# A change to a kernel

A Trainium2 kernel in Tile for eight cores. Each change is traced through the code before it is run; then its result is given, and at the end why.

## The inputs

From the reference program:

~~~python
kernel_name = 'mk_metaformer_d1_conv_nhwc256_r4_46091d'
~~~

The reference program's inputs, by name, type and shape, before any split over the cores:

~~~text
x: bfloat16 [16, 56, 56, 64]
L0_conv_W_qkv: bfloat16 [64, 192]
L0_conv_W_proj: bfloat16 [64, 64]
L0_conv_b_proj: bfloat16 [64]
L0_conv_W_k: bfloat16 [64, 64]
L0_conv_W_gt: bfloat16 [64, 64]
L0_ffn_gate_w: bfloat16 [64, 8]
L0_ffn_gate_b: bfloat16 [8]
L0_ffn_w1: bfloat16 [8, 64, 256]
L0_ffn_b1: bfloat16 [8, 256]
L0_ffn_w2: bfloat16 [8, 256, 64]
L0_ffn_b2: bfloat16 [8, 64]
~~~

## The kernel

This version passes the check below. Parts that the changes do not touch are left out, as marked.

~~~python
import numpy as np
import concourse.bass as bass
import concourse.tile as tile
from concourse import mybir
from concourse.kernels.custom_comms.mesh import tile_mesh_allgather_device
DT = mybir.dt
F32, BF16, F16, U32 = DT.float32, DT.bfloat16, DT.float16, DT.uint32
A = mybir.AluOpType
AF = mybir.ActivationFunctionType
AX = mybir.AxisListType
GROUPS = [list(range(8))]
P, T, C = 112, 28, 64
N = P * T
KEEP = N // 2
H = KEEP // 2
NS = H // P
R = KEEP - int((1.0 - 0.3) * KEEP)
UNM = H - R
MN = H + UNM
MP = 1098
Q = 122
NQ = 9
TOPK = MN // 8
NH, HD = 8, 8
SCALE = HD ** -0.5
E, FF = 8, 256
# ... lines 27 to 33 stand in the diff
def input_shard_spec():
    return {"x": (("core_a", "core_b", "hbm"), None, None, None)}
def kernel(tc, ins, outs):
    nc = tc.nc
    V, S, G, PE, SY = nc.vector, nc.scalar, nc.gpsimd, nc.tensor, nc.sync
    out = outs[0]
    def dbg(name, ap):
        if DBG is not None and name in DBG:
            SY.dma_start(out=DBG[name], in_=ap)
    def inline(name, arr):
        return nc.inline_tensor(np.ascontiguousarray(arr, dtype=np.float32), name=name)
    def mm(o, lhsT, rhs, start, stop, cols=None, **kw):
        n = rhs.shape[-1]
        for c0 in range(0, n, 512):
            c1 = min(n, c0 + 512)
            PE.matmul(o[:, c0:c1], lhsT, rhs[:, c0:c1], start=start, stop=stop, **kw)
    pid = SY.partition_id()
    with (
        tc.tile_pool(name="const", bufs=1) as cp,
        tc.tile_pool(name="keep", bufs=1) as kp,
        tc.tile_pool(name="dram", bufs=1, space=bass.MemoryType.DRAM) as dp,
        tc.tile_pool(name="psum", bufs=1, space=bass.MemoryType.PSUM) as pp,
    ):
        def u(n=512):
            return pp.tile([128, 512], F32, tag="u", name="u", bufs=3)
        def u16(dt=BF16):
# ... lines 60 to 68 stand in the diff
        tri = cp.tile([P, P], F32, name="tri")
        SY.dma_start(out=tri[:], in_=inline("c_tri", tri_np)[:])
        trit = cp.tile([P, P], F32, name="trit")
        SY.dma_start(out=trit[:], in_=inline("c_trit", tri_np.T)[:])
        ident = cp.tile([128, 128], F32, name="ident")
# ... lines 74 to 86 stand in the diff
        SY.dma_start(out=ind[:], in_=inline("c_ind", ind_np)[:])
        identh = cp.tile([128, 128], F16, name="identh")
        V.tensor_copy(out=identh[:], in_=ident[:])
        scn = cp.tile([P, NS], F32, name="scn")
        SY.dma_start(out=scn[:], in_=inline("c_srcid", np.arange(H).reshape(NS, P).T)[:])
        isdst = cp.tile([Q, NQ], F32, name="isdst")
        SY.dma_start(out=isdst[:], in_=inline("c_isdst", (np.arange(MP) < H).reshape(NQ, Q).T)[:])
        z0c = cp.tile([128, 1], F32, name="z0c")
        V.memset(z0c[:], Z0)
        pcol = cp.tile([Q, NQ], F32, name="pcol")
        SY.dma_start(out=pcol[:], in_=inline("c_pcol", np.arange(MP).reshape(NQ, Q).T)[:])
        first8 = cp.tile([P, E], F32, name="first8")
        SY.dma_start(out=first8[:], in_=inline("c_first8", 8.0 - np.arange(8))[:].partition_broadcast(P))
        onesf = cp.tile([128, 128], F32, name="onesf")
        V.memset(onesf[:], 1.0)
        onesb = cp.tile([128, 128], BF16, name="onesb")
# ... lines 103 to 105 left out
        eps5 = cp.tile([128, 1], F32, name="eps5")
        V.memset(eps5[:], 1e-5)
        eps30 = cp.tile([128, 1], F32, name="eps30")
        V.memset(eps30[:], 1e-30)
# ... lines 110 to 134 stand in the diff
        SY.dma_start(out=gb[:], in_=ins["L0_ffn_gate_b"][:].partition_broadcast(P))
        w1a = cp.tile([72, E, FF], BF16, name="w1a")
        V.memset(w1a[64:72, :, :], -1e30)
        SY.dma_start(out=w1a[0:64, :, :], in_=ins["L0_ffn_w1"].rearrange("e d f -> d e f"))
# ... lines 139 to 141 left out
        SY.dma_start(out=w2[:], in_=ins["L0_ffn_w2"].rearrange("e (h f) d -> f e h d", h=2))
        b2 = cp.tile([72, C], BF16, name="b2")
        SY.dma_start(out=b2[64:72, :], in_=ins["L0_ffn_b2"][:, :])
# ... lines 145 to 150 left out
        def layernorm(wp, src, eps, outp, tmp):
# ... lines 152 to 161 left out
            V.tensor_tensor(out=outp, in0=tmp, in1=bc_t(vs[:], C), op=A.mult)
            yield
        def split(src, hl):
            S.activation(hl[:, :, 0:C], src, AF.Copy)
# ... lines 166 to 173 stand in the diff
            xhl = wp.tile([P, T, 2 * C], BF16, tag="xhl", name="xhl")
            ms_ = wp.tile([P, C], F32, tag="msum", name="msum")
            V.tensor_reduce(out=ms_[:], in_=xf[:].rearrange("p t c -> p c t"), op=A.add, axis=AX.X)
            ps = u()
# ... lines 178 to 186 left out
            wrow = wp.tile([P, C], F32, tag="wrow", name="wrow")
            V.tensor_scalar(out=wrow[:], in0=ps[:P, 0:C], scalar1=SCALE, scalar2=None, op0=A.mult)
            V.tensor_tensor(out=tmp[:], in0=xf[:], in1=bc_c(wrow[:], T), op=A.mult)
            sc = wp.tile([P, T], F32, tag="sc", name="sc")
# ... lines 191 to 259 stand in the diff
                S.activation(rn[:, half, :], nps[:P, 0:NS], AF.Sqrt)
                V.reciprocal(out=rn[:, half, :], in_=rn[:, half, :])
                yield
            bps = w()
# ... lines 264 to 276 stand in the diff
                i8 = wp.tile([P, 8], U32, tag="i8", name="i8", bufs=2)
                V.max(out=m8[:], in_=sm[:])
                V.max_index(out=i8[:], in_max=m8[:], in_values=sm[:])
                G.tensor_copy(out=mcol[:, t:t + 1], in_=m8[:, 0:1])
# ... lines 281 to 283 left out
            md = dp.tile([H], F32, name=f"md{b}")
            SY.dma_start(out=md[:].rearrange("(t p) -> p t", p=P), in_=mcol[:])
            mrow = wp.tile([P, H], F32, tag="f1", name="mrow", bufs=2)
            SY.dma_start(out=mrow[:], in_=md[:].partition_broadcast(P))
# ... lines 288 to 300 stand in the diff
            mg = wp.tile([P, NS], F32, tag="mg", name="mg")
            V.tensor_scalar(out=mg[:], in0=r2[:], scalar1=float(R), scalar2=None, op0=A.is_lt)
            V.tensor_scalar(out=r2[:], in0=r2[:], scalar1=float(H - R), scalar2=None, op0=A.add)
            V.tensor_tensor(out=dcol[:], in0=dcol[:], in1=r2[:], op=A.subtract)
# ... lines 305 to 325 stand in the diff
            rc = wp.tile([Q, NQ], F32, tag="rc", name="rc")
# ... lines 327 to 378 stand in the diff
            sg = kp.tile([Q, NQ, NH], F32, name=f"sg{b}")
            V.tensor_scalar(out=sg[:], in0=sgp[:Q, 0:NQ * NH].rearrange("p (i h) -> p i h", h=NH), scalar1=0.0, scalar2=None, op0=A.max)
            S.activation(sg[:], sg[:], AF.Sqrt, bias=eps30[:Q])
# ... lines 382 to 405 stand in the diff
                yield
            tab = dp.tile([KEEP, 1], F32, name=f"tab{b}")
            tabv = tab[:].rearrange("(t p two) o -> p t two o", p=P, two=2)
            SY.dma_start(out=tabv[:, :, 0, 0], in_=dcol[:])
# ... lines 410 to 424 left out
        def logits(hd, wp):
            b, h = divmod(hd, NH)
            g, j = divmod(h, 4)
            d = st[b]
# ... lines 429 to 435 stand in the diff
                    ps = u()
                    PE.matmul(ps[:Q, 0:c1 - c0], d["qn"][g][rows, i * Q:i * Q + Q], d["kc"][g][rows, c0:c1], start=True, stop=True, tile_position=(32 * j, 0))
                    S.activation(z[:, c0:c1], ps[:Q, 0:c1 - c0], AF.Copy)
                yield
# ... lines 440 to 458 stand in the diff
            t_ = wp.tile([Q, NQ], F32, tag="thr", name="thr", bufs=8)
            dl = wp.tile([Q, NQ], F32, tag="dl", name="dl", bufs=8)
            if p == 0:
                V.tensor_scalar(out=dl[:], in0=c_[:], scalar1=float(TOPK), scalar2=SLOPE, op0=A.subtract, op1=A.mult)
                V.tensor_scalar(out=t_[:], in0=dl[:], scalar1=Z0, scalar2=None, op0=A.add)
            else:
                a_ = wp.tile([Q, NQ], F32, tag="u1", name="u1", bufs=3)
                V.scalar_tensor_tensor(out=a_[:], in0=s["c"][:], scalar=0.01, in1=c_[:], op0=A.add, op1=A.subtract)
                V.reciprocal(out=a_[:], in_=a_[:])
                V.tensor_tensor(out=a_[:], in0=s["dl"][:], in1=a_[:], op=A.mult)
                V.tensor_scalar(out=a_[:], in0=a_[:], scalar1=0.3 * SLOPE, scalar2=3.0 * SLOPE, op0=A.max, op1=A.min)
                V.scalar_tensor_tensor(out=dl[:], in0=c_[:], scalar=float(TOPK), in1=a_[:], op0=A.subtract, op1=A.mult)
                V.tensor_tensor(out=t_[:], in0=s["t"][:], in1=dl[:], op=A.add)
            s["c"], s["t"], s["dl"] = c_, t_, dl
            if p == PASSES - 1:
                b, h = divmod(hd, NH)
                g, j = divmod(h, 4)
                d = st[b]
                V.scalar_tensor_tensor(out=d["qtp"][:, g, :, 32 * j], in0=t_[:], scalar=-1.0, in1=d["sg"][:, :, h], op0=A.mult, op1=A.mult)
                dbg(f"thr{b}{h}", t_[:])
        def weigh(b, g, wp):
            d = st[b]
            kc, vtok = d["kc"][g], d["vtok"]
# ... lines 482 to 486 left out
            o = pp.tile([128, 1536], F32, tag="o", name="o", bufs=1)
            def collect(kt, j, r_, m_, kn_):
                for k in range(3):
                    oo = o[32 * j:32 * j + 32, 512 * k:512 * k + W3]
# ... lines 491 to 514 stand in the diff
            for k in range(3):
                S.activation(ob[:, k * W3:k * W3 + W3], o[:, 512 * k:512 * k + W3], AF.Copy)
            for k in range(3):
                ps = u()
                for i in range(3):
                    PE.matmul(ps[:Q, 128 * i:128 * i + 128], ob[:, (3 * k + i) * Q:(3 * k + i) * Q + Q], ident[:], start=True, stop=True)
                ov = ps[:Q, 0:384].rearrange("p (i j s) -> p i j s", i=3, j=4)
                rc = wp.tile([Q, 3, 4], F32, tag="orc", name="orc", bufs=2)
# ... lines 523 to 531 stand in the diff
                    lanes[4 * hd + 2 * p + hd % 2] = (hd, p)
            wgens = []
# ... lines 534 to 543 stand in the diff
                            start(zhead // NH)
# ... lines 545 to 562 stand in the diff
                            b, g, _ = wgens.pop(0)
                            if g == 1:
                                finished(b)
                    yield
# ... lines 567 to 574 stand in the diff
                if g == 1:
                    finished(b)
        def route(b, wp, lp):
# ... lines 578 to 581 left out
            for i in range(NQ):
                ps = u16()
                PE.transpose(ps[:64, 0:Q], xa[:, i, :, :].rearrange("p h e -> p (h e)"), identb[:Q, :Q])
                xt = wp.tile([64, Q], BF16, tag="xat", name="xat", bufs=2)
                S.activation(xt[:], ps[:64, 0:Q], AF.Copy)
                ps2 = u()
                PE.matmul(ps2[:Q, 0:C], xt[:], wp2[0:64, :], start=True, stop=True)
                S.activation(ya[:, i, :], ps2[:Q, 0:C], AF.Copy)
            pr = wp.tile([P, T], F32, tag="pr", name="pr")
            V.tensor_scalar(out=pr[:], in0=d["rcol"][:], scalar1=float(KEEP), scalar2=None, op0=A.is_ge)
# ... lines 592 to 599 stand in the diff
            G.tensor_tensor(out=t32[:], in0=xin[:], in1=bc_c(bproj[:], T), op=A.add)
            for t0 in range(0, T, 4):
                xpt = wp.tile([128, 4, P], BF16, tag="xpt", name="xpt", bufs=2)
                ps = u16()
# ... lines 604 to 609 left out
                acc = w()
                for k in range(4):
                    o_ = acc[:P, k * C:k * C + C]
# ... lines 613 to 638 left out
            oh = lp.tile([P, T, E], F32, name=f"oh{b}")
# ... lines 640 to 662 left out
            ha = wp.tile([P, T, 72], BF16, tag="xin", name="ha")
# ... lines 664 to 673 left out
        def ffn(b, wp, lp):
# ... lines 675 to 679 left out
            for t0 in range(0, T, 4):
                acc = w()
                rhs = hta[:, t0:t0 + 4, :].rearrange("p k n -> p (k n)")
                for u8 in (0, 8):
# ... lines 684 to 693 left out
                    for k in range(4):
                        o_ = acc[:P, k * C:k * C + C]
# ... lines 696 to 702 left out
        def finish(b, off, wp):
            d = st[b]
            base = wp.tile([P, E], F32, tag="base", name="base")
            V.tensor_tensor(out=base[:], in0=d["pre"][:], in1=off[:P, :], op=A.add)
# ... lines 707 to 710 left out
            V.tensor_tensor(out=pos[:], in0=pos[:], in1=d["oh"][:], op=A.mult)
            kt = wp.tile([P, T], F32, tag="kt", name="kt")
# ... lines 713 to 729 left out
        def chain(*gens):
            for g_ in gens:
                yield from g_
        def run(g_):
            for _ in g_:
                pass
        gen = [None, None]
# ... lines 737 to 762 stand in the diff
            run(route(1, wt, wl))
            mine = kp.tile([128, E], F32, name="mine")
            V.tensor_tensor(out=mine[:], in0=tots[:, 0, :], in1=tots[:, 1, :], op=A.add)
            alls = kp.tile([128, 8, E], F32, name="alls")
# ... lines 767 to 780 left out
~~~

## The check

Each version is built for the chip and then run in the instruction-level simulator with its race detector on. The run must end, and the outputs must be finite and agree with the reference within bounds. A version can fail by a data race, a semaphore race, a deadlock, NaN or inf, wrong values, a read of memory that it has not written, or a refusal by the build. The simulator fills memory that was never written with NaN and refuses most reads of bytes that still belong to an earlier tile. Tile gives a tile its slot at its first write; tiles of one tag take their slots in the order in which the code first writes them, while other ready work may be reordered; a deadlock over slots is found when the kernel is built.

## Change 1, to the kernel above

~~~diff
--- before.py
+++ after.py
@@ -27,7 +27,7 @@
 CAP = 7840
 PASSES = 4
 W3 = 366
-RANKED = 15
+ZB = 23
 Z0 = 1.1503
 SLOPE = 1.0 / (MN * 0.2059)
 DBG = None
@@ -60,9 +60,11 @@
             return pp.tile([128, 1024], dt, tag="u", name="u16", bufs=3)
         def w():
             return pp.tile([128, 1024], F32, tag="w", name="w", bufs=1)
-        iota_rank_np = np.concatenate([np.arange(0, KEEP, 2), np.arange(1, KEEP, 2)])
-        iota_rank = cp.tile([P, KEEP], F16, name="iota_rank")
-        G.dma_start(out=iota_rank[:], in_=inline("c_iota_rank", iota_rank_np)[:].partition_broadcast(P))
+        xins = []
+        for b in range(2):
+            xin = kp.tile([P, T, C], BF16, name=f"xin{b}")
+            (SY if b == 0 else S).dma_start(out=xin[:], in_=ins["x"][b].rearrange("h w c -> (h w) c").rearrange("(p t) c -> p t c", p=P))
+            xins.append(xin)
         iota_m = cp.tile([P, MP], F16, name="iota_m")
         G.dma_start(out=iota_m[:], in_=inline("c_iota_m", np.arange(MP))[:].partition_broadcast(P))
         tri_np = (np.arange(P)[:, None] < np.arange(P)[None, :]).astype(np.float32)
@@ -74,13 +76,15 @@
         SY.dma_start(out=ident[:], in_=inline("c_ident", np.eye(128))[:])
         identb = cp.tile([128, 128], BF16, name="identb")
         V.tensor_copy(out=identb[:], in_=ident[:])
-        ii = cp.tile([128, C], BF16, name="ii")
-        G.dma_start(out=ii[:], in_=inline("c_ii", np.concatenate([np.eye(64), np.eye(64)]))[:])
+        ii = cp.tile([128, 128], BF16, name="ii")
+        G.dma_start(out=ii[:], in_=inline("c_ii", np.tile(np.eye(64), (2, 2)))[:])
+        behind = cp.tile([P, T], F32, name="behind")
+        SY.dma_start(out=behind[:], in_=inline("c_behind", np.tile(N - (np.arange(T) + 1) * P, (P, 1)))[:])
         d64 = np.arange(64)
         blk = cp.tile([64, 64], F32, name="blk")
         SY.dma_start(out=blk[:], in_=inline("c_blk", (d64[:, None] // 8 == d64[None, :] // 8) / MN)[:])
-        headsum = cp.tile([64, NH], F32, name="headsum")
-        SY.dma_start(out=headsum[:], in_=inline("c_headsum", d64[:, None] // 8 == np.arange(8)[None, :])[:])
+        headsum = cp.tile([64, NH], BF16, name="headsum")
+        G.dma_start(out=headsum[:], in_=inline("c_headsum", d64[:, None] // 8 == np.arange(8)[None, :])[:])
         ind_np = np.zeros((128, 1))
         ind_np[::32] = 1.0
         ind = cp.tile([128, 1], F32, name="ind")
@@ -110,25 +114,26 @@
         before = cp.tile([128, 8], F32, name="before")
         rt = inline("c_before", (np.arange(8)[None, :] < np.arange(8)[:, None]))
         SY.dma_start(out=before[:].unsqueeze(1), in_=rt[bass.ds(pid, 1), :].partition_broadcast(128))
-        wk2 = cp.tile([128, C], BF16, name="wk2")
+        wk2 = cp.tile([128, 128], BF16, name="wk2")
         wp2 = cp.tile([128, C], BF16, name="wp2")
         gw2 = cp.tile([128, E], BF16, name="gw2")
         for i in range(2):
-            SY.dma_start(out=wk2[64 * i:64 * i + 64, :], in_=ins["L0_conv_W_k"][:, :])
+            for k in range(2):
+                SY.dma_start(out=wk2[64 * i:64 * i + 64, 64 * k:64 * k + 64], in_=ins["L0_conv_W_k"][:, :])
             SY.dma_start(out=wp2[64 * i:64 * i + 64, :], in_=ins["L0_conv_W_proj"][:, :])
             SY.dma_start(out=gw2[64 * i:64 * i + 64, :], in_=ins["L0_ffn_gate_w"][:, :])
         wgt = cp.tile([64, C], F32, name="wgt")
         G.dma_start(out=wgt[:], in_=ins["L0_conv_W_gt"][:, :])
         wkt_ps = u16()
-        PE.transpose(wkt_ps[:64, :64], wk2[0:64, :], identb[0:64, 0:64])
+        PE.transpose(wkt_ps[:64, :64], wk2[0:64, 0:64], identb[0:64, 0:64])
         wkt = cp.tile([64, C], F32, name="wkt")
         V.tensor_copy(out=wkt[:], in_=wkt_ps[:64, :64])
-        wqkv = cp.tile([64, 192], F32, name="wqkv")
-        G.dma_start(out=wqkv[:], in_=ins["L0_conv_W_qkv"][:, :])
-        V.tensor_scalar(out=wqkv[:, 0:64], in0=wqkv[:, 0:64], scalar1=SCALE, scalar2=None, op0=A.mult)
-        wkp = cp.tile([64, 2, 128], F32, name="wkp")
+        wqkvb = cp.tile([128, 192], BF16, name="wqkvb")
+        for i in range(2):
+            SY.dma_start(out=wqkvb[64 * i:64 * i + 64, :], in_=ins["L0_conv_W_qkv"][:, :])
+        wkp = cp.tile([128, 2, 128], BF16, name="wkp")
         V.memset(wkp[:], 0.0)
-        V.tensor_copy(out=wkp[:].rearrange("c g (j r) -> c g j r", r=32)[:, :, :, 1:9], in_=wqkv[:, 64:128].rearrange("c (g j e) -> c g j e", g=2, j=4))
+        V.tensor_copy(out=wkp[:].rearrange("c g (j r) -> c g j r", r=32)[:, :, :, 1:9], in_=wqkvb[:, 64:128].rearrange("c (g j e) -> c g j e", g=2, j=4))
         bproj = cp.tile([P, C], BF16, name="bproj")
         SY.dma_start(out=bproj[:], in_=ins["L0_conv_b_proj"][:].partition_broadcast(P))
         gb = cp.tile([P, E], BF16, name="gb")
@@ -166,8 +171,7 @@
             G.tensor_tensor(out=hl[:, :, C:2 * C], in0=src, in1=hl[:, :, 0:C], op=A.subtract)
         def pre(b, wp):
             d = st[b]
-            xin = wp.tile([P, T, C], BF16, tag="xin", name="xin")
-            SY.dma_start(out=xin[:], in_=ins["x"][b].rearrange("h w c -> (h w) c").rearrange("(p t) c -> p t c", p=P))
+            xin = xins[b]
             xf = wp.tile([P, T, C], F32, tag="xf", name="xf")
             tmp = wp.tile([P, T, C], F32, tag="srow", name="xtmp")
             yield from layernorm(wp, xin[:], eps6, xf[:], tmp[:])
@@ -191,69 +195,95 @@
             V.tensor_reduce(out=sc[:], in_=tmp[:], op=A.add, axis=AX.X)
             scd = dp.tile([N], F32, name=f"scd{b}")
             SY.dma_start(out=scd[:].rearrange("(p t) -> p t", p=P), in_=sc[:])
+            scol = wp.tile([P, T], F32, tag="scol", name="scol")
+            SY.dma_start(out=scol[:], in_=scd[:].rearrange("(t p) -> p t", p=P))
             srow = wp.tile([P, N], F32, tag="srow", name="srow")
             SY.dma_start(out=srow[:], in_=scd[:].partition_broadcast(P))
-            scol = wp.tile([P, T], F32, tag="scol", name="scol")
-            S.dma_start(out=scol[:], in_=scd[:].rearrange("(t p) -> p t", p=P))
             split(xf[:], xhl)
             d["xhl"] = dp.tile([P, T, 2 * C], BF16, name=f"xhld{b}")
-            SY.dma_start(out=d["xhl"][:], in_=xhl[:])
-            yield
+            G.dma_start(out=d["xhl"][:], in_=xhl[:])
+            yield
+            rk = pp.tile([128, 1536], F32, tag="o", name="rk", bufs=1)
+            cc = wp.tile([P, T], F32, tag="cc", name="cc")
+            V.memset(cc[:, T - 1:T], 0.0)
+            W = 10 * P
+            for t in range(T):
+                a0 = t * P
+                n = N - a0
+                mk = wp.tile([P, N], BF16, tag="rmask", name="rmask", bufs=2)
+                s1 = scol[:, t:t + 1]
+                eq = wp.tile([P, P], BF16, tag="req", name="req", bufs=2)
+                V.scalar_tensor_tensor(out=eq[:], in0=srow[:, a0:a0 + P], scalar=s1, in1=tri[:], op0=A.is_equal, op1=A.mult)
+                V.scalar_tensor_tensor(out=mk[:, 0:P], in0=srow[:, a0:a0 + P], scalar=s1, in1=eq[:], op0=A.is_lt, op1=A.add)
+                if n > P:
+                    V.tensor_scalar(out=mk[:, P:n], in0=srow[:, a0 + P:N], scalar1=s1, scalar2=None, op0=A.is_le)
+                    S.activation(mk[:, P:n], mk[:, P:n], AF.Copy, accum_out=cc[:, t:t + 1])
+                c0 = a0
+                while c0 < N:
+                    k, f = divmod(c0, W)
+                    c1 = min(N, (k + 1) * W, k * W + (f // 512 + 1) * 512)
+                    last = (min(N, (k + 1) * W, k * W + (f // 512 + 1) * 512) - 1) // P
+                    PE.matmul(rk[32 * k:32 * k + 1, f:f + c1 - c0], onesb[:P, 0:1], mk[:, c0 - a0:c1 - a0], start=(t == 0), stop=(t == last), tile_position=(0, 32 * k))
+                    c0 = c1
+                if t % 2:
+                    yield
+            rrow = wp.tile([65, W], F32, tag="xf", name="rrow")
             rkd = dp.tile([N], F32, name=f"rkd{b}")
-            def ties(rk, t, a0):
-                eq = wp.tile([P, P], BF16, tag="req", name="req", bufs=2)
-                V.scalar_tensor_tensor(out=eq[:], in0=srow[:, t * P:t * P + P], scalar=scol[:, t:t + 1], in1=tri[:], op0=A.is_equal, op1=A.mult)
-                o0 = t * P - a0
-                cuts = [o0] + [k for k in (512, 1024) if o0 < k < o0 + P] + [o0 + P]
-                for c0, c1 in zip(cuts[:-1], cuts[1:]):
-                    PE.matmul(rk[0:1, c0:c1], onesb[:P, 0:1], eq[:, c0 - o0:c1 - o0], start=False, stop=False)
-            for i0, i1 in ((0, 10), (10, 20), (20, 28)):
-                a0, a1 = i0 * P, i1 * P
-                rk = pp.tile([128, 1536], F32, tag="o", name="rk", bufs=1)
-                for t in range(T):
-                    mk = wp.tile([P, 10 * P], BF16, tag="rmask", name="rmask", bufs=3)
-                    s1 = scol[:, t:t + 1]
-                    cut = min(max(P * (t + 1), a0), a1)
-                    if cut > a0:
-                        V.tensor_scalar(out=mk[:, 0:cut - a0], in0=srow[:, a0:cut], scalar1=s1, scalar2=None, op0=A.is_lt)
-                    if cut < a1:
-                        V.tensor_scalar(out=mk[:, cut - a0:a1 - a0], in0=srow[:, cut:a1], scalar1=s1, scalar2=None, op0=A.is_le)
-                    if t == 0:
-                        mm(rk[0:1, :], onesb[:P, 0:1], mk[:, 0:a1 - a0], True, False)
-                    if i0 <= t < i1:
-                        ties(rk, t, a0)
-                    if t:
-                        mm(rk[0:1, :], onesb[:P, 0:1], mk[:, 0:a1 - a0], False, t == T - 1)
-                    if t % 7 == 6:
-                        yield
-                rrow = wp.tile([1, 10 * P], F32, tag="xin", name="rrow")
-                S.activation(rrow[0:1, 0:a1 - a0], rk[0:1, 0:a1 - a0], AF.Copy)
-                SY.dma_start(out=rkd[a0:a1].unsqueeze(0), in_=rrow[0:1, 0:a1 - a0])
+            for k in range(3):
+                n = min(W, N - k * W)
+                if k % 2:
+                    V.tensor_copy(out=rrow[32 * k:32 * k + 1, 0:n], in_=rk[32 * k:32 * k + 1, 0:n])
+                else:
+                    S.activation(rrow[32 * k:32 * k + 1, 0:n], rk[32 * k:32 * k + 1, 0:n], AF.Copy)
+                SY.dma_start(out=rkd[k * W:k * W + n].unsqueeze(0), in_=rrow[32 * k:32 * k + 1, 0:n])
+            V.tensor_tensor(out=cc[:], in0=behind[:], in1=cc[:], op=A.subtract)
+            ps = u()
+            PE.transpose(ps[:T, 0:P], cc[:], ident[:P, :P])
+            ccr = wp.tile([T, P], F32, tag="ccr", name="ccr")
+            V.tensor_copy(out=ccr[:], in_=ps[:T, 0:P])
+            ccd = dp.tile([N], F32, name=f"ccd{b}")
+            SY.dma_start(out=ccd[:].rearrange("(t p) -> t p", t=T), in_=ccr[:])
             rcol = kp.tile([P, T], F32, name=f"rcol{b}")
             SY.dma_start(out=rcol[:], in_=rkd[:].rearrange("(p t) -> p t", p=P))
+            ccol = wp.tile([P, T], F32, tag="ccol", name="ccol")
+            SY.dma_start(out=ccol[:], in_=ccd[:].rearrange("(p t) -> p t", p=P))
+            V.tensor_tensor(out=rcol[:], in0=rcol[:], in1=ccol[:], op=A.add)
             d["rcol"] = rcol
             dbg(f"rank{b}", rcol[:])
             rku = kp.tile([P, T], U32, name=f"rku{b}")
             V.tensor_copy(out=rku[:], in_=rcol[:])
+            yield
+            xr = dp.tile([KEEP, 2 * C], BF16, name=f"xr{b}")
+            sent = []
+            for t in range(T):
+                i_ = G.indirect_dma_start(out=xr[:], out_offset=bass.IndirectOffsetOnAxis(ap=rku[:, t:t + 1], axis=0), in_=xhl[:, t, :], in_offset=None, oob_is_err=False)
+                for o_ in sent:
+                    tc.declare_no_dep(i_.ins, o_.ins, reason="distinct rows")
+                sent.append(i_)
+            xrv = xr[:].rearrange("(t p two) c -> p t two c", p=P, two=2)
+            xs = wp.tile([P, NS, 128], BF16, tag="xs", name="xs")
+            l0 = SY.dma_start(out=xs[:], in_=xrv[:, :, 0, :])
+            xd = wp.tile([P, NS, 128], BF16, tag="xd", name="xd")
+            l1 = SY.dma_start(out=xd[:], in_=xrv[:, :, 1, :])
+            for l_ in (l0, l1):
+                for o_ in sent:
+                    tc.add_manual_dep(l_.ins, o_.ins.name, mybir.DependencyInfo(mybir.DependencyClass.Sync, mybir.DependencyReason.DATA), reason="rows written")
+            yield
+            kn = wp.tile([128, 2, H], F32, tag="xf", name="kn")
+            rn = wp.tile([P, 2, NS], F32, tag="rn", name="rn")
             xc = []
-            kn = wp.tile([64, 2, H], F32, tag="xf", name="kn")
-            rn = wp.tile([P, 2, NS], F32, tag="rn", name="rn")
-            for half in range(2):
-                ps = w()
-                for t in range(T):
-                    oh = wp.tile([P, H], BF16, tag="rmask", name="oh", bufs=3)
-                    V.tensor_scalar(out=oh[:], in0=iota_rank[:, half * H:half * H + H], scalar1=rcol[:, t:t + 1], scalar2=None, op0=A.is_equal)
-                    mm(ps[:, 0:H], xhl[:, t, :], oh[:], t == 0, t == T - 1)
-                    if t % 7 == 6:
-                        yield
+            for half, xt in enumerate((xs, xd)):
+                ps = u16()
+                for t in range(NS):
+                    PE.transpose(ps[:, t * P:t * P + P], xt[:, t, :], identb[:P, :P])
                 x_ = wp.tile([128, H], BF16, tag=f"xc{half}", name="xc")
                 S.activation(x_[:], ps[:, 0:H], AF.Copy)
                 xc.append(x_)
                 kps = w()
-                mm(kps[:64, 0:H], wk2[:], x_[:], True, True)
-                S.activation(kn[:, half, :], kps[:64, 0:H], AF.Copy)
+                mm(kps[:, 0:H], wk2[:], x_[:], True, True)
+                S.activation(kn[:, half, :], kps[:, 0:H], AF.Copy)
                 sq = wp.tile([64, H], F32, tag="f1", name="ksq", bufs=2)
-                S.activation(sq[:], kn[:, half, :], AF.Square)
+                S.activation(sq[:], kn[0:64, half, :], AF.Square)
                 nps = u()
                 for t in range(NS):
                     PE.matmul(nps[:P, t:t + 1], sq[:, t * P:t * P + P], onesf[:64, 0:1], start=True, stop=True)
@@ -264,13 +294,21 @@
             for t in range(NS):
                 cuts = [t * P] + [k for k in (512,) if t * P < k < t * P + P] + [t * P + P]
                 for c0, c1 in zip(cuts[:-1], cuts[1:]):
-                    PE.matmul(bps[:64, c0:c1], rn[:, 1, t:t + 1].broadcast_to([P, 64]), ident[:P, c0 - t * P:c1 - t * P], start=True, stop=True)
-            V.tensor_tensor(out=kn[:, 1, :], in0=kn[:, 1, :], in1=bps[:64, 0:H], op=A.mult)
+                    PE.matmul(bps[:, c0:c1], rn[:, 1, t:t + 1].broadcast_to([P, 128]), ident[:P, c0 - t * P:c1 - t * P], start=True, stop=True)
+            V.tensor_tensor(out=kn[:, 1, :], in0=kn[:, 1, :], in1=bps[:, 0:H], op=A.mult)
+            kh = wp.tile([128, 3, H], BF16, tag="rmask", name="kh", bufs=2)
+            S.activation(kh[:, 0:2, :], kn[:], AF.Copy)
+            V.tensor_tensor(out=kh[0:64, 2, :], in0=kn[0:64, 1, :], in1=kh[0:64, 1, :], op=A.subtract)
+            V.tensor_tensor(out=kh[64:128, 0, :], in0=kn[64:128, 0, :], in1=kh[64:128, 0, :], op=A.subtract)
+            yield
             mcol = wp.tile([P, NS], F32, tag="mcol", name="mcol")
             dcol = wp.tile([P, NS], F32, tag="dcol", name="dcol")
             for t in range(NS):
                 ps = w()
-                mm(ps[:P, 0:H], kn[:, 0, t * P:t * P + P], kn[:, 1, :], True, True)
+                ts_ = slice(t * P, t * P + P)
+                for c0, c1 in ((0, 512), (512, H)):
+                    PE.matmul(ps[:P, c0:c1], kh[:, 0, ts_], kh[:, 1, c0:c1], start=True, stop=False)
+                    PE.matmul(ps[:P, c0:c1], kh[0:64, 0, ts_], kh[0:64, 2, c0:c1], start=False, stop=True)
                 sm = wp.tile([P, H], F32, tag="f1", name="sim", bufs=2)
                 S.activation(sm[:], ps[:P, 0:H], AF.Copy)
                 m8 = wp.tile([P, 8], F32, tag="m8", name="m8", bufs=2)
@@ -288,13 +326,15 @@
             c3 = wp.tile([P, NS, 3], F32, tag="c3", name="c3")
             V.memset(c3[:], 0.0)
             for t in range(NS):
-                mk = wp.tile([P, H], BF16, tag="rmask", name="mk2", bufs=3)
+                mk = wp.tile([P, H], BF16, tag="rmask", name="mk2", bufs=2)
                 s1 = mcol[:, t:t + 1]
                 if t:
                     V.tensor_scalar(out=mk[:, 0:t * P], in0=mrow[:, 0:t * P], scalar1=s1, scalar2=None, op0=A.is_ge, op1=A.add, accum_out=c3[:, t, 0:1])
                 V.tensor_scalar(out=mk[:, t * P:H], in0=mrow[:, t * P:H], scalar1=s1, scalar2=None, op0=A.is_gt, op1=A.add, accum_out=c3[:, t, 1:2])
                 eq = wp.tile([P, P], BF16, tag="req", name="req", bufs=2)
                 V.scalar_tensor_tensor(out=eq[:], in0=mrow[:, t * P:t * P + P], scalar=s1, in1=trit[:], op0=A.is_equal, op1=A.mult, accum_out=c3[:, t, 2:3])
+                if t % 2:
+                    yield
             yield
             r2 = wp.tile([P, NS], F32, tag="r2", name="r2")
             V.tensor_reduce(out=r2[:], in_=c3[:], op=A.add, axis=AX.X)
@@ -305,21 +345,21 @@
             V.tensor_tensor(out=dcol[:], in0=dcol[:], in1=mg[:], op=A.mult)
             V.tensor_tensor(out=dcol[:], in0=dcol[:], in1=r2[:], op=A.add)
             dbg(f"c{b}", dcol[:])
-            xs = wp.tile([P, NS, 128], BF16, tag="xs", name="xs")
-            for t in range(NS):
-                ps = u16()
-                PE.transpose(ps[:P, 0:128], xc[0][:, t * P:t * P + P], identb[:])
-                S.activation(xs[:, t, :], ps[:P, 0:128], AF.Copy)
+            xs2 = wp.tile([P, 2, NS, 2, C], BF16, tag="xhl", name="xs2")
+            for k in range(2):
+                for h in range(2):
+                    G.tensor_copy(out=xs2[:, h, :, k, :], in_=xs[:, :, 64 * h:64 * h + 64])
             accw, accu, cps = w(), u(), u()
-            acc = [accw[:64, 0:W3], accw[:64, 512:512 + W3], accu[:64, 0:W3]]
+            acc = [accw[:, 0:W3], accw[:, 512:512 + W3], accu[:, 0:W3]]
             for t in range(NS):
                 oh = wp.tile([P, MP], BF16, tag="ohm", name="ohm", bufs=2)
                 V.tensor_scalar(out=oh[:], in0=iota_m[:], scalar1=dcol[:, t:t + 1], scalar2=None, op0=A.is_equal)
-                for k in range(3):
-                    PE.matmul(acc[k], xs[:, t, 0:64], oh[:, k * W3:k * W3 + W3], start=(t == 0), stop=False)
-                    PE.matmul(acc[k], xs[:, t, 64:128], oh[:, k * W3:k * W3 + W3], start=False, stop=(t == NS - 1))
+                for h in range(2):
+                    for k in range(3):
+                        PE.matmul(acc[k], xs2[:, h, t, :, :].rearrange("p k c -> p (k c)"), oh[:, k * W3:k * W3 + W3], start=(t + h == 0), stop=(t == NS - 1 and h == 1))
                 for i in range(NQ):
                     PE.matmul(cps[:Q, i:i + 1], oh[:, i * Q:i * Q + Q], onesb[:P, 0:1], start=(t == 0 and i == 0), stop=(t == NS - 1 and i == NQ - 1))
+                yield
             for k in range(3):
                 n = min(H - k * W3, W3)
                 PE.matmul(acc[k][:, 0:n], ii[:], xc[1][:, k * W3:k * W3 + n], start=False, stop=True, skip_group_check=True)
@@ -327,52 +367,63 @@
             V.tensor_tensor(out=rc[:], in0=cps[:Q, 0:NQ], in1=isdst[:], op=A.add)
             V.tensor_scalar(out=rc[:], in0=rc[:], scalar1=1.0, scalar2=None, op0=A.max)
             V.reciprocal(out=rc[:], in_=rc[:])
-            xm = wp.tile([64, MP], F32, tag="xf", name="xm")
+            yield
+            xm = wp.tile([128, MP], F32, tag="xf", name="xm")
             for k in range(3):
                 S.activation(xm[:, k * W3:k * W3 + W3], acc[k], AF.Copy)
             for k in range(3):
                 bps = u()
                 for i in range(3):
-                    PE.matmul(bps[:64, i * Q:i * Q + Q], rc[:, 3 * k + i:3 * k + i + 1].broadcast_to([Q, 64]), ident[:Q, :Q], start=True, stop=True)
-                V.tensor_tensor(out=xm[:, k * W3:k * W3 + W3], in0=xm[:, k * W3:k * W3 + W3], in1=bps[:64, 0:W3], op=A.mult)
-            dbg(f"xm{b}", xm[:])
-            yield
-            ktok = wp.tile([Q, NQ, 64], F32, tag="ktok", name="ktok")
+                    PE.matmul(bps[:, i * Q:i * Q + Q], rc[:, 3 * k + i:3 * k + i + 1].broadcast_to([Q, 128]), ident[:Q, :Q], start=True, stop=True)
+                V.tensor_tensor(out=xm[:, k * W3:k * W3 + W3], in0=xm[:, k * W3:k * W3 + W3], in1=bps[:, 0:W3], op=A.mult)
+            dbg(f"xm{b}", xm[0:64, :])
+            xmh = wp.tile([128, MP], BF16, tag="ohm", name="xmh", bufs=2)
+            xbar = wp.tile([128, 1], F32, tag="xbar", name="xbar")
+            S.activation(xmh[:], xm[:], AF.Copy, accum_out=xbar[:])
+            xbb = wp.tile([128, 1], BF16, tag="xbb", name="xbb")
+            V.tensor_copy(out=xbb[:], in_=xbar[:])
+            V.tensor_tensor(out=xmh[64:128, :], in0=xm[64:128, :], in1=xmh[64:128, :], op=A.subtract)
+            yield
+            ktok = wp.tile([Q, NQ, 64], BF16, tag="ktok", name="ktok")
             qtp = kp.tile([Q, 2, NQ, 128], F16, name=f"qtp{b}")
             G.memset(qtp[:], 0.0)
             vtok = kp.tile([Q, NQ, NH, 32], BF16, name=f"vtok{b}")
             G.memset(vtok[:], 0.0)
             G.memset(vtok[:, :, :, HD:HD + 1], 1.0)
-            for i in range(NQ):
+            for i0 in range(0, NQ, 2):
+                n = min(2, NQ - i0)
                 ps = u()
-                PE.matmul(ps[:Q, 0:192], xm[:, i * Q:i * Q + Q], wqkv[:], start=True, stop=True)
-                S.activation(qtp[:, :, i, :].rearrange("p g (j r) -> p g j r", r=32)[:, :, :, 1:9], ps[:Q, 0:64].rearrange("p (g j e) -> p g j e", g=2, j=4), AF.Copy)
-                V.tensor_copy(out=ktok[:, i, :], in_=ps[:Q, 64:128])
-                S.activation(vtok[:, i, :, 0:HD], ps[:Q, 128:192].rearrange("p (h d) -> p h d", h=NH), AF.Copy)
-                if i % 3 == 2:
+                for i in range(n):
+                    PE.matmul(ps[:Q, 192 * i:192 * i + 192], xmh[:, (i0 + i) * Q:(i0 + i) * Q + Q], wqkvb[:], start=True, stop=True)
+                for i in range(n):
+                    S.activation(qtp[:, :, i0 + i, :].rearrange("p g (j r) -> p g j r", r=32)[:, :, :, 1:9], ps[:Q, 192 * i:192 * i + 64].rearrange("p (g j e) -> p g j e", g=2, j=4), AF.Copy, scale=SCALE)
+                    V.tensor_copy(out=vtok[:, i0 + i, :, 0:HD], in_=ps[:Q, 192 * i + 128:192 * i + 192].rearrange("p (h d) -> p h d", h=NH))
+                if i0 == 4:
                     yield
+                S.activation(ktok[:, i0:i0 + n, :], ps[:Q, 0:192 * n].rearrange("p (i c) -> p i c", c=192)[:, :, 64:128], AF.Copy)
+            yield
             d["vtok"], d["qtp"] = vtok, qtp
             cov, row = u(), u()
             for i in range(NQ):
                 PE.matmul(cov[:64, 0:64], ktok[:, i, :], ktok[:, i, :], start=(i == 0), stop=False)
-                PE.matmul(row[0:1, 0:64], onesf[:Q, 0:1], ktok[:, i, :], start=(i == 0), stop=(i == NQ - 1))
+                PE.matmul(row[0:1, 0:64], onesb[:Q, 0:1], ktok[:, i, :], start=(i == 0), stop=(i == NQ - 1))
             r1 = wp.tile([1, 2, 64], F32, tag="r1", name="r1")
             V.tensor_copy(out=r1[:, 0, :], in_=row[0:1, 0:64])
             V.tensor_scalar(out=r1[:, 1, :], in0=row[0:1, 0:64], scalar1=-1.0 / MN, scalar2=None, op0=A.mult)
             PE.matmul(cov[:64, 0:64], r1[:, 1, :], r1[:, 0, :], start=False, stop=True)
-            sblk = wp.tile([64, 64], F32, tag="sblk", name="sblk")
+            sblk = wp.tile([64, 64], BF16, tag="sblk", name="sblk")
             V.tensor_tensor(out=sblk[:], in0=cov[:64, 0:64], in1=blk[:], op=A.mult)
-            qp = wp.tile([64, 2, MP], F32, tag="srow", name="qp")
+            qp = wp.tile([64, 2, MP], BF16, tag="srow", name="qp")
             q64, prod = qp[:, 0, :], qp[:, 1, :]
             for k in range(3):
                 cs = slice(k * W3, k * W3 + W3)
                 ps = u()
-                PE.matmul(ps[:64, 0:W3], wqkv[:, 0:64], xm[:, cs], start=True, stop=True)
-                S.activation(q64[:, cs], ps[:64, 0:W3], AF.Copy)
+                PE.matmul(ps[:64, 0:W3], wqkvb[:, 0:64], xmh[:, cs], start=True, stop=True)
+                S.activation(q64[:, cs], ps[:64, 0:W3], AF.Copy, scale=SCALE)
                 ps = u()
                 PE.matmul(ps[:64, 0:W3], sblk[:], q64[:, cs], start=True, stop=True)
                 V.tensor_tensor(out=prod[:, cs], in0=ps[:64, 0:W3], in1=q64[:, cs], op=A.mult)
-            yield
+                yield
             sgp = u()
             for i in range(NQ):
                 PE.matmul(sgp[:Q, i * NH:i * NH + NH], prod[:, i * Q:i * Q + Q], headsum[:], start=True, stop=True)
@@ -382,24 +433,23 @@
             rsg = wp.tile([Q, NQ, NH], F32, tag="rsg", name="rsg")
             V.reciprocal(out=rsg[:], in_=sg[:])
             d["sg"] = sg
-            xbar = wp.tile([64, 1], F32, tag="xbar", name="xbar")
-            V.tensor_reduce(out=xbar[:], in_=xm[:, 0:MN], op=A.add, axis=AX.X)
+            yield
             d["qn"], d["kc"] = [], []
             for g in range(2):
-                qnt = wp.tile([Q, NQ, 128], F16, tag="ohm", name="qnt", bufs=2)
+                qnt = wp.tile([Q, NQ, 128], F16, tag="qnt", name="qnt")
                 G.memset(qnt[:], 0.0)
                 V.tensor_tensor(out=qnt[:].rearrange("p i (j r) -> p i j r", r=32)[:, :, :, 1:9], in0=qtp[:, g, :, :].rearrange("p i (j r) -> p i j r", r=32)[:, :, :, 1:9], in1=rsg[:, :, 4 * g:4 * g + 4].unsqueeze(3).broadcast_to([Q, NQ, 4, HD]), op=A.mult)
                 qn = kp.tile([128, MP], F16, name=f"qn{b}{g}")
                 to_rows(qnt[:], qn)
                 kbp = u()
-                PE.matmul(kbp[:, 0:1], wkp[:, g, :], xbar[:], start=True, stop=True)
+                PE.matmul(kbp[:, 0:1], wkp[0:64, g, :], xbb[0:64, :], start=True, stop=True)
                 kb = wp.tile([128, 1], F32, tag="kb", name="kb")
                 V.scalar_tensor_tensor(out=kb[:], in0=kbp[:, 0:1], scalar=-1.0 / MN, in1=ind[:], op0=A.mult, op1=A.add)
                 kc = kp.tile([128, MP], F16, name=f"kc{b}{g}")
                 for k in range(3):
                     cs = slice(k * W3, k * W3 + W3)
                     ps = u()
-                    PE.matmul(ps[:, 0:W3], wkp[:, g, :], xm[:, cs], start=True, stop=True)
+                    PE.matmul(ps[:, 0:W3], wkp[:, g, :], xmh[:, cs], start=True, stop=True)
                     S.activation(kc[:, cs], ps[:, 0:W3], AF.Identity, bias=kb[:])
                 d["qn"].append(qn)
                 d["kc"].append(kc)
@@ -429,7 +479,7 @@
             rows = slice(32 * j, 32 * j + 9)
             zs[hd] = []
             for i in range(NQ):
-                z = wp.tile([Q, MP], F16, tag="z", name="z", bufs=18)
+                z = wp.tile([Q, MP], F16, tag="z", name="z", bufs=ZB)
                 zs[hd].append(z)
                 for k in range(3):
                     c0, c1 = k * W3, min(k * W3 + W3, MN)
@@ -440,19 +490,20 @@
         def count(hd, p, na, wp):
             s = thr.setdefault(hd, {})
             c_ = wp.tile([Q, NQ], F32, tag="cnt", name="cnt", bufs=8)
+            s["new"] = c_
             nd = NQ - na
-            for i in range(NQ):
-                z = zs[hd][i][:, 0:MN]
-                if i >= nd:
-                    mk = wp.tile([Q, MP], F16, tag="mka", name="mka", bufs=1)
-                    S.activation(mk[:, 0:MN], z, AF.Sign, scale=-1.0, bias=(z0c[:Q] if p == 0 else s["t"][:, i:i + 1]), accum_out=c_[:, i:i + 1])
-                else:
-                    mk = wp.tile([Q, MP], F16, tag="mk", name="mk", bufs=1)
-                    V.tensor_scalar(out=mk[:, 0:MN], in0=z, scalar1=(Z0 if p == 0 else s["t"][:, i:i + 1]), scalar2=None, op0=A.is_ge, op1=A.add, accum_out=c_[:, i:i + 1])
-                yield
-            if na:
-                G.tensor_scalar(out=c_[:, nd:NQ], in0=c_[:, nd:NQ], scalar1=-0.5, scalar2=0.5 * MN, op0=A.mult, op1=A.add)
-            s["new"] = c_
+            def on_act(i, t_):
+                mk = wp.tile([Q, MP], F16, tag="mka", name="mka", bufs=1)
+                S.activation(mk[:, 0:MN], zs[hd][i][:, 0:MN], AF.Sign, scale=-1.0, bias=(z0c[:Q] if p == 0 else t_[:, i:i + 1]), accum_out=c_[:, i:i + 1])
+                if i == NQ - 1:
+                    G.tensor_scalar(out=c_[:, nd:NQ], in0=c_[:, nd:NQ], scalar1=-0.5, scalar2=0.5 * MN, op0=A.mult, op1=A.add)
+            for i in range(nd):
+                mk = wp.tile([Q, MP], F16, tag="mk", name="mk", bufs=1)
+                V.tensor_scalar(out=mk[:, 0:MN], in0=zs[hd][i][:, 0:MN], scalar1=(Z0 if p == 0 else s["t"][:, i:i + 1]), scalar2=None, op0=A.is_ge, op1=A.add, accum_out=c_[:, i:i + 1])
+                yield
+            for i in range(nd, NQ):
+                later.append((on_act, i, s.get("t")))
+                yield
         def step(hd, p, wp):
             s = thr[hd]
             c_ = s["new"]
@@ -491,24 +542,29 @@
                     v_ = vtok[:kn_, kt, 4 * g + j, :]
                     PE.matmul(oo, v_, r_[:kn_, k * W3:k * W3 + W3], start=(kt == 0), stop=False, tile_position=(0, 32 * j))
                     PE.matmul(oo, v_, m_[:kn_, k * W3:k * W3 + W3], start=False, stop=(kt == NQ - 1), tile_position=(0, 32 * j))
-            late = []
+            def masks(kt, j, e_, kn_):
+                r_ = wp.tile([Q, MP], BF16, tag="r", name="r", bufs=3)
+                V.tensor_scalar(out=r_[:kn_, :], in0=e_[:kn_, :], scalar1=1.0, scalar2=0.0, op0=A.subtract, op1=A.max)
+                m_ = wp.tile([Q, MP], BF16, tag="m", name="m", bufs=3)
+                V.tensor_scalar(out=m_[:kn_, :], in0=e_[:kn_, :], scalar1=1.0, scalar2=None, op0=A.is_ge)
+                return kt, j, r_, m_, kn_
+            first, late = [], []
             for kt in range(NQ):
                 kn_ = Q if kt < NQ - 1 else MN - (NQ - 1) * Q
                 for j in range(4):
                     rows = slice(32 * j, 32 * j + 9)
-                    e_ = wp.tile([Q, MP], BF16, tag="e", name="e", bufs=2)
+                    if len(late) == 2:
+                        collect(*late.pop(0))
+                    e_ = wp.tile([Q, MP], BF16, tag="e", name="e", bufs=3)
                     for k in range(3):
                         ps = u()
                         PE.matmul(ps[:kn_, 0:W3], kc[rows, kt * Q:kt * Q + kn_], qa[rows, k * W3:k * W3 + W3], start=True, stop=True, tile_position=(32 * j, 0))
                         S.activation(e_[:kn_, k * W3:k * W3 + W3], ps[:kn_, 0:W3], AF.Exp)
-                    r_ = wp.tile([Q, MP], BF16, tag="r", name="r", bufs=4)
-                    V.tensor_scalar(out=r_[:kn_, :], in0=e_[:kn_, :], scalar1=1.0, scalar2=0.0, op0=A.subtract, op1=A.max)
-                    m_ = wp.tile([Q, MP], BF16, tag="m", name="m", bufs=4)
-                    V.tensor_scalar(out=m_[:kn_, :], in0=e_[:kn_, :], scalar1=1.0, scalar2=None, op0=A.is_ge)
-                    late.append((kt, j, r_, m_, kn_))
-                    if len(late) > 2:
-                        collect(*late.pop(0))
+                    if first:
+                        late.append(masks(*first.pop(0)))
+                    first.append((kt, j, e_, kn_))
                     yield
+            late.append(masks(*first.pop(0)))
             for l_ in late:
                 collect(*l_)
             ob = wp.tile([128, MP], F32, tag="ob", name="ob", bufs=1)
@@ -523,9 +579,9 @@
                 V.reciprocal(out=rc[:], in_=ov[:, :, :, HD])
                 V.tensor_tensor(out=xa[:, 3 * k:3 * k + 3, 4 * g:4 * g + 4, :], in0=ov[:, :, :, 0:HD], in1=rc[:].unsqueeze(3).broadcast_to([Q, 3, 4, HD]), op=A.mult)
             yield
-        zs, thr = {}, {}
+        zs, thr, later = {}, {}, []
         def attend(wp, heads, start, finished):
-            nslot = 4 * heads + 4
+            nslot = 4 * heads + 5
             lanes = {}
             for hd in range(heads):
                 for p in range(PASSES):
@@ -534,10 +590,10 @@
             start(0)
             for _ in logits(0, wp):
                 yield
-            zg = {}
+            zg, ended = {}, []
             for slot in range(nslot):
                 cur = lanes.get(slot)
-                zhead = {3: (slot + 1) // 4, 4: slot // 4, 6: (slot + 2) // 4, 7: (slot + 1) // 4}.get(slot % 8)
+                zhead = {2: (slot + 2) // 4, 3: (slot + 1) // 4, 5: (slot + 3) // 4, 6: (slot + 2) // 4}.get(slot % 8)
                 if zhead is not None and zhead < heads:
                     if zhead not in zg:
                         if zhead % NH == 0:
@@ -545,18 +601,22 @@
                         zg[zhead] = logits(zhead, wp)
                 else:
                     zhead = None
-                if slot >= 19 and (slot - 19) % 16 == 0:
-                    b, g = divmod((slot - 19) // 16, 2)
+                if slot >= 21 and (slot - 21) % 16 == 0:
+                    b, g = divmod((slot - 21) // 16, 2)
                     wgens.append((b, g, weigh(b, g, wp)))
                 if cur:
                     hd, p = cur
                     if p:
                         step(hd, p - 1, wp)
                     c_ = count(hd, p, 2 if zhead is None else 1, wp)
+                acts, later[:] = later[:], []
                 for i in range(NQ):
                     if cur:
                         next(c_)
-                    if zhead is not None and i % 2 == (1 if slot % 8 in (3, 6) else 0):
+                    if acts and i in (1, 4, 7):
+                        f_, k_, t_ = acts.pop(0)
+                        f_(k_, t_)
+                    if zhead is not None and i % 2 == (1 if slot % 8 in (2, 5) else 0):
                         next(zg[zhead])
                     if wgens and (not cur or (zhead is None and (slot + i) % 2 == 0)):
                         if next(wgens[0][2], 0) == 0:
@@ -567,8 +627,11 @@
                 if cur:
                     for _ in c_:
                         pass
-                    if p == PASSES - 1:
-                        step(hd, p, wp)
+                if ended:
+                    step(*ended.pop(), wp)
+                if cur and p == PASSES - 1:
+                    ended.append((hd, p))
+            wgens.append((1, 1, weigh(1, 1, wp)))
             for b, g, w_ in wgens:
                 for _ in w_:
                     yield
@@ -592,8 +655,7 @@
             xp = wp.tile([P, T, 2 * C], BF16, tag="xp", name="xp")
             SY.dma_start(out=xp[:], in_=d["xhl"][:])
             G.tensor_tensor(out=xp[:], in0=xp[:], in1=bc_t(pr[:], 2 * C), op=A.mult)
-            xin = wp.tile([P, T, C], BF16, tag="xin", name="xin")
-            SY.dma_start(out=xin[:], in_=ins["x"][b].rearrange("h w c -> (h w) c").rearrange("(p t) c -> p t c", p=P))
+            xin = xins[b]
             idrow = wp.tile([Q, N], F16, tag="row6", name="idrow")
             G.dma_start(out=idrow[:], in_=d["idd"][:].partition_broadcast(Q))
             t32 = lp.tile([P, T, C], F32, name=f"t32{b}")
@@ -737,26 +799,37 @@
         right = [tc.tile_pool(name="pre1", bufs=1, side="right")]
         w1 = right[0].__enter__()
         gen[1] = pre(1, w1)
-        with tc.tile_pool(name="pre0", bufs=1, side="left") as w0:
-            for i, _ in enumerate(pre(0, w0)):
-                if i >= RANKED:
-                    next(gen[1], None)
-        wa_guard = tc.tile_pool(name="attn", bufs=1, side="left")
-        wa = wa_guard.__enter__()
-        fill = [gen[1], 5]
-        def start(b):
-            if b == 1:
-                run(gen[1])
-        def finished(b):
-            if b == 0:
-                right[0].__exit__(None, None, None)
-                right[0] = tc.tile_pool(name="tail", bufs=1, side="right")
-                wt = right[0].__enter__()
-                fill[:] = [chain(route(0, wt, wt), ffn(0, wt, wt)), 5, wt]
-        for i, _ in enumerate(attend(wa, 2 * NH, start, finished)):
-            if i % fill[1] == 0:
-                next(fill[0], None)
-        run(fill[0])
+        ordered = {mybir.EngineType.PE, mybir.EngineType.Activation, mybir.EngineType.DVE}
+        def steps(g_, n):
+            for _ in range(n):
+                next(g_, None)
+        if True:
+            with tc.tile_pool(name="pre0", bufs=1, side="left") as w0:
+                gen[0] = pre(0, w0)
+                steps(gen[0], 3)
+                steps(gen[1], 3)
+                steps(gen[0], 16)
+                steps(gen[1], 7)
+                for _ in range(8):
+                    steps(gen[0], 1)
+                    steps(gen[1], 1)
+                run(gen[0])
+            wa_guard = tc.tile_pool(name="attn", bufs=1, side="left")
+            wa = wa_guard.__enter__()
+            fill = [gen[1], 5]
+            def start(b):
+                if b == 1:
+                    run(gen[1])
+            def finished(b):
+                if b == 0:
+                    right[0].__exit__(None, None, None)
+                    right[0] = tc.tile_pool(name="tail", bufs=1, side="right")
+                    wt = right[0].__enter__()
+                    fill[:] = [chain(route(0, wt, wt), ffn(0, wt, wt)), 8, wt]
+            for i, _ in enumerate(attend(wa, 2 * NH, start, finished)):
+                if i % fill[1] == 0:
+                    next(fill[0], None)
+            run(fill[0])
         wt = fill[2]
         wa_guard.__exit__(None, None, None)
         with tc.tile_pool(name="late", bufs=1, side="left") as wl:
~~~

### Trace

1. Hunks in order:
- `RANKED` becomes `ZB = 23`.
- `iota_rank` goes; `xins` are two kept tiles.
- `ii` and `wk2` widen to 128 columns; `behind` is new; `headsum` becomes BF16.
- `wqkvb` [128,192] replaces `wqkv`; `wkp` becomes BF16, 128 rows.
- `pre`: triangular ranking in PSUM tag `o`, scatter through DRAM `xr`, transposes in place of one-hot gathers, hi/lo products for `kn` and `xm`, tags `xd`, `qnt`, `cc`, `ccr`, `ccol`, `xbb`, and more yields.
- `count` defers ScalarE work in `later`; `step` moves; `weigh` gets `e` 3, `r` 3, `m` 3.
- `attend`: new slot map. `route` reads `xins`. The driver interleaves `gen[0]` and `gen[1]`.

2. Constants: P=112, T=28, N=3136, KEEP=1568, H=784, NS=7, R=1568-1097=471, UNM=313, MN=1097, MP=1098, W=1120.

3. Rank PSUM writes. At t=0 the pieces for k=0 are f 0..512, 512..1024, 1024..1120; k=1 the same; k=2 covers 2240..3136 as 512 and 384. Each piece is one bank in quadrant k. Does a `start=(t == 0)` clear a neighbour's bits? The Trainium skill's PSUM page makes the zero region bank × written quadrant; eight pieces, eight distinct pairs. At t=4, a0=448 writes 448..512, with `last`=511//112=4, so stop falls there; t=5 starts at 560. At t=27, a0=3024 is k=2, f=784, bank 1, and last=3135//112=27. Groups close properly.

4. Rank values. For column j the PSUM sum counts i in tiles up to j's with s_j < s_i, plus ties where i is earlier (`tri` in the own tile, `is_le` for later tiles). `cc[i]` counts later j with s_j <= s_i, and `behind - cc` counts later j that are larger. Together this is the full descending rank, with distinct values. `cc[:, T-1:T]` is memset because n > P fails at t=27; `behind` there is 0. `cc` [112,28] transposes to [28,112], goes out as `(t p)` and returns as `(p t)`, matching `rkd`.

5. `rrow` [65,W] takes tag `xf` after `split` has read `xf`; only rows 0, 32, 64 are written and only those are sent. ScalarE and VectorE read `rk` in different quadrants. Closed.

6. Scatter. 28 indirect DMAs write `xr` rows by `rku`, with dependencies among them dropped. Two writes to one row? Ranks are distinct, so rows below KEEP are each named once. Ranks 1568..3135 lie outside `xr`, and the call has `oob_is_err=False` but no explicit bound. Whether the bound comes from the tensor shape is not printed; the name of the flag suggests such rows are skipped. This stays open as the riskiest access. Reads: `l0` and `l1` each receive a Sync dependency on every entry of `sent`, so all 28 complete before either load. All 1568 rows are written, so no unwritten byte is read.

7. Row order: `(t p two)` gives `xs[p,t]` rank 2(112t+p), `xd` the odd one; the removed `iota_rank` put even ranks first too, and `scn` uses 112t+p. Transposes fill 7×112=784 bf16 columns of a 1024-column bank; each starts at a multiple of 224 bytes and is even in length, so pairs are aligned words.

8. Similarity. `kh[0:64,0:2]` is hi; `kh[64:128,0]` becomes lo of kn0; `kh[64:128,1]` stays hi; `kh[0:64,2]` is lo of kn1. The K=128 product is hi·hi+lo·hi, the K=64 one hi·lo. `kh[64:128,2]` is unwritten; is it read? The operand is `kh[0:64, 2, ...]`, so no. VectorE inputs share quadrants. Size 4704 bytes fits the 6272-byte `rmask` slot.

9. Merge. `xs2[:, h, t]` is [112, (k c)=128], giving both halves the same sum; start at t+h=0 for each of three banks. `ii` as tiled identities adds `xc[1]` hi+lo to both halves, widths 366, 366, 52. `xs2` takes the `xhl` slot after the tracked scatter reads: 3584 of 7168 bytes.

10. `xmh`: ScalarE writes hi in both halves, VectorE turns 64:128 into lo, `wqkvb` is stacked twice, so the product is (hi+lo)·W. The sum now spans MP rather than MN: column 1097 matches no destination, so it is zero. SCALE moves from the weights to the copies for `qtp` and `q64`. Matmul pairs are all BF16: `prod`/`headsum`, `sblk`/`q64`, `wkp`/`xbb`, `onesb`/`ktok`; `r1` pairs with `r1` in F32. The BF16 `xbb` shifts all keys of a head alike, and thresholds are found on those same keys. The spread `sg`, now computed from BF16 operands, divides `qn` and multiplies back in `step`, so it cancels.

11. Slots across yields. `accw` holds `w`, `accu` and `cps` hold two of three `u`. Can the other generator block them for ever? Their release needs the remaining `oh` products and the `xm` and `rc` reads, none of which needs a further `u` or `w`; the third `u` turns over. `rk` of each generator releases by its own products and its readouts into `rrow`. `ktok`'s read after the yield holds one `u` but waits on nothing new.

12. `attend`. Lanes 4hd+2p+hd%2: head 0 at 0,2,4,6; head 1 at 5,7,9,11. Deferred ScalarE counts from slot s run in s+1 (i=1,4), and the `step` before the head's next pass comes at s+2. `t_` is captured after the step; at p=0 `z0c` is used. Last lane 60+6+1=67, its final step at slot 68, and `nslot`=69. Logits: slots 2 and 3 give 4+5=9 for head 1, first counted at 5; slots 5 and 6 for head 2, counted at 8.

13. `z` slots: heads 0 and 1 hold 18 of 23. Head 2 writes four in slot 5 and one in slot 6 before the spare five end; the sixth, at i=2 of slot 6, needs head 0's z0, whose last count is at i=0. The two ScalarE-held tiles free in slot 7, not needed earlier. No cycle.

14. `weigh` starts at 21, 37, 53, after head 3's last step at slot 20; the fourth is appended at the end. `late` reaches three only at the drain, against three `r` and `m`; `e` needs two of three.

15. Space: `z` adds 11040 bytes, `xins` 7168, `rmask` 5824, against `iota_rank` 3136 and the old `xin` tag. The base has left-out tiles, so a total cannot be formed.

16. No fault follows from the printed lines. The riskiest access is the `xr` scatter and its loads, closed by the `add_manual_dep` loop; the bound for ranks past KEEP and the space remain residual doubts. The forecast is a pass.

Verdict before the run: it passes the check (chance of passing: 71 in 100).

### Result

The version passed the check.

## Why change 1 passed

A near version read memory that it had not written, or went out of bounds:

~~~text
concourse.bass_interp.WorkerFailure: Worker process crashed during simulation: 1 (exit code 1), 2 (exit code 1), 3 (exit code 1), 4 (exit code 1), 5 (exit code 1), 6 (exit code 1), 7 (exit code 1), 8 (exit code 1)
Worker 1 raised RuntimeError: Attempt to read data for psum tensor rk_244 (id: 5) accessed memory that's partially uninitialized
(The other workers' errors are in this exception's `raised`, and on stderr.)
~~~

From that version to this one (the hunks that bear on the fault; 11 others are left out):

~~~diff
--- before.py
+++ after.py
@@ -227,11 +226,14 @@
                     PE.matmul(rk[32 * k:32 * k + 1, f:f + c1 - c0], onesb[:P, 0:1], mk[:, c0 - a0:c1 - a0], start=(t == 0), stop=(t == last), tile_position=(0, 32 * k))
                     c0 = c1
-                if t % 4 == 3:
+                if t % 2:
                     yield
             rrow = wp.tile([65, W], F32, tag="xf", name="rrow")
-            S.activation(rrow[:], rk[0:65, 0:W], AF.Copy)
             rkd = dp.tile([N], F32, name=f"rkd{b}")
             for k in range(3):
                 n = min(W, N - k * W)
+                if k % 2:
+                    V.tensor_copy(out=rrow[32 * k:32 * k + 1, 0:n], in_=rk[32 * k:32 * k + 1, 0:n])
+                else:
+                    S.activation(rrow[32 * k:32 * k + 1, 0:n], rk[32 * k:32 * k + 1, 0:n], AF.Copy)
                 SY.dma_start(out=rkd[k * W:k * W + n].unsqueeze(0), in_=rrow[32 * k:32 * k + 1, 0:n])
             V.tensor_tensor(out=cc[:], in0=behind[:], in1=cc[:], op=A.subtract)
~~~

The easiest place to break was the readout of the rank row from PSUM. The matmuls write `rk[32 * k:32 * k + 1, f:f + c1 - c0]`, so only partitions 0, 32 and 64 of the tile are ever written, and on partition 64 only 896 of the 1120 columns (N - 2W = 3136 - 2240).

The near version copied the whole block with `S.activation(rrow[:], rk[0:65, 0:W], AF.Copy)`. That reads 62 partitions no matmul names, and columns 896 to 1119 of row 64. The message fits this: a read of psum tensor `rk_244` "accessed memory that's partially uninitialized"; it names the tensor, not the partitions. The simulator's rule comes from the message and the stated check.

The version under test reads row by row: `rk[32 * k:32 * k + 1, 0:n]` with `n = min(W, N - k * W)`. At t=0 the matmuls cover precisely these bytes (1120, 1120 and 896 columns), so every read follows a write. `rrow` is likewise sent only as `rrow[32 * k:32 * k + 1, 0:n]`.

The near version's other differences (the yield interval shown and the 11 hunks left out) were not isolated by its run.

The trace in hindsight. Step 5 decided it, with step 3's coverage: of `rrow`, which is filled row by row from `rk`, "only rows 0, 32, 64 are written and only those are sent". It did not spell out that row 64 holds 896 columns, which `n` respects, though step 3 counted 512 and 384. One count in step 13 is false: in slot 6 `zhead` is 2, so `count` gets `na` = 1 and only one tile of head 0 is left to ScalarE in slot 7, not two; its conclusion that there is no cycle stands. Step 6 rested on a guess about the scatter's bound, and step 15 on left-out tiles; the pass settles both for the build and the simulator, not for the chip.

To carry over. When matmuls write scattered single rows of a PSUM tile, compare each readout's partitions and columns with the written ones, including the short last piece.
